# A change to a kernel

A Trainium2 kernel in raw Bass. Each change is traced through the code before it is run; then its result is given, and at the end why.

## The inputs

The reference program's inputs, by name, type and shape:

~~~text
x: float32 [1, 2048, 256]
ctx_1024: float32 [1, 1601, 256]
g_xattn: float32 [1]
g_ffn: float32 [1]
L0_xattn_Wq: float32 [256, 32]
L0_xattn_bq: float32 [32]
L0_xattn_Wk: float32 [256, 32]
L0_xattn_bk: float32 [32]
L0_xattn_Wv: float32 [256, 32]
L0_xattn_bv: float32 [32]
L0_xattn_Wo: float32 [32, 256]
L0_xattn_bo: float32 [256]
L0_ffn_router_w: float32 [256, 8]
L0_ffn_router_b: float32 [8]
L0_ffn_w1: float32 [8, 256, 1024]
L0_ffn_b1: float32 [8, 1024]
L0_ffn_w2: float32 [8, 1024, 256]
L0_ffn_b2: float32 [8, 256]
~~~

## The kernel

This version passes the check below. Parts that the changes do not touch are left out, as marked.

~~~python
from contextlib import ExitStack
import numpy as np
import concourse.bass as bass
from concourse import mybir
F32 = mybir.dt.float32
F32R = mybir.dt.float32r
BF16 = mybir.dt.bfloat16
U16 = mybir.dt.uint16
I32 = mybir.dt.int32
U32 = mybir.dt.uint32
ALU = mybir.AluOpType
ACT = mybir.ActivationFunctionType
AX = mybir.AxisListType
P = 128
S = 2048
D = 256
KEYS = 1601
NH = 8
HD = 4
# ... lines 20 to 25 left out
NC = 4
CT = QT // NC
CW = CT * P
NKT = -(-KEYS // P)
FULLKT = KEYS // P
KREST = KEYS - FULLKT * P
HG = 4
NG = NH // HG
KB = [(0, 512), (512, 512), (1024, 512), (1536, KREST)]
NKB = len(KB) * NG
MAXW = 401
MAXSTEP = 400
QUARTERS = 4
UQ = 2
UW = UQ * P
PARTS = CT // UQ
PER_CHUNK = NG * PARTS
UNITS = NC * PER_CHUNK
TILES = UQ * 2 * QUARTERS
LEAD = 4
PROBS = 6
ROW_V = 28
# ... lines 48 to 54 left out
KD = D // P
NF = FF // P
UP_BANKS = (3, 4, 7)
NT = TOPK // P
# ... lines 59 to 68 left out
C_HEAD = 389
# ... lines 70 to 73 left out
C_END = C_IOTA + P
# ... lines 75 to 96 left out
def build(nc, x, ctxt, g_x, g_f, Wq, bq, Wk, bk, Wv, bv, Wo, bo, rw, rb, w1, b1, w2, b2, cf, cdigits, out, x2d):
    x_v = x.rearrange("o (p t) d -> (o p) t d", t=QT)
    out_v = out.rearrange("o (p t) d -> (o p) t d", t=QT)
    out_rows = out.rearrange("o s d -> (o s) d")
    x2_v = x2d.rearrange("(p t) d -> p t d", t=QT)
# ... lines 102 to 105 left out
    with es:
        def sb(name, shape, dt=F32):
            return es.enter_context(nc.sbuf_tensor(name, shape, dt))
        def sem(name):
            return es.enter_context(nc.semaphore(name))
        cst = sb("cst", [P, C_END])
        digits = sb("digits", [P, STEPS, WAYS - 1, E])
        ident = cst[:, C_ID:C_ID + P]
        ident_bf = sb("ident_bf", [P, P], BF16)
# ... lines 115 to 122 left out
        b2b = sb("b2b", [P, E, D])
        w1raw = sb("w1raw", [P, KD, FF])
        w2raw = sb("w2raw", [P, NF, D])
        w1h = sb("w1h", [P, KD, FF], F32R)
        w1l = sb("w1l", [P, KD, FF], F32R)
        w2h = sb("w2h", [P, NF, D], F32R)
        w2l = sb("w2l", [P, NF, D], F32R)
# ... lines 130 to 147 stand in the diff
        mparts = ar("mparts", [P, UQ, HG, 32], BF16)
        mquart = ar("mquart", [P, 2, UQ, 2, 2, QUARTERS])
        nmax = ar("nmax", [P, UQ, HG])
        wq_sb = ar("wq_sb", [P, KD, 32])
        wk_sb = ar("wk_sb", [P, KD, 32])
        wv_sb = ar("wv_sb", [P, KD, 32])
        bias_sb = ar("bias_sb", [1, 3 * 32])
        wqr = ar("wqr", [P, KD, NG, P])
        wkr = ar("wkr", [P, KD, NG, P])
        bqkr = ar("bqkr", [1, 2 * NG, P])
        biasqk = ar("biasqk", [P, 2 * NG])
        biasneg = ar("biasneg", [P, 2 * NG])
        wo_sb = ar("wo_sb", [2 * NH * HD, D])
# ... lines 161 to 166 left out
        negmu = ar("negmu", [P, UQ])
# ... lines 168 to 178 left out
        probs = ar("probs", [P, PROBS, HG, UW])
        x2 = ar("x2", [P, CT, D])
# ... lines 181 to 209 left out
        met = sb("met", [P, 2, WAYS, E])
# ... lines 211 to 224 left out
        ps = es.enter_context(nc.psum_tensor("ps", [P, 8, 512], F32))
        PV, JOB, SPARE = 7, 2, 7
# ... lines 227 to 229 left out
        s_cst, s_wts, s_gate, s_rwts, s_b1, s_b2 = [sem(n) for n in ("consts_in", "weights_in", "gates_in", "router_in", "b1_in", "b2_in")]
        s_x = [sem(f"x_in{c}") for c in range(NC)]
        s_ctx = [sem(f"ctx_in{c}") for c in range(4)]
        s_zero, s_wrep, s_tg, s_bob, s_bf = [sem(n) for n in ("zeroed", "weights_spread", "tanh_done", "bo_scaled", "consts_cast")]
        s_biasp, s_bias = sem("bias_psum"), sem("bias_ready")
        s_ct, s_ctt, s_ctt1 = sem("ctx_transposed"), sem("ctx_taken_low_half"), sem("ctx_taken_high_half")
        s_kp = sem("k_projected")
        s_v, s_vp = sem("v_transposed"), sem("v_ready")
        s_st1, s_mv1, s_ve1, s_rs1, s_xn = [sem(n) for n in ("ln1_stats", "ln1_mean_var", "ln1_var_eps", "ln1_rstd", "ln1_out")]
# ... lines 239 to 246 stand in the diff
        s_sc, s_ex, s_pv, s_o = sem("scores"), sem("probs_ready"), sem("pv_done"), sem("o_taken")
        s_S, s_rec, s_on = sem("o_transposed"), sem("rowsum_inverse"), sem("o_normalised")
        s_N, s_Nt = sem("o_back"), sem("o_back_taken")
        s_wt = sem("wo_scaled")
        s_W, s_x1, s_X, s_Xt, s_R, s_lg = [sem(n) for n in ("wo_done", "x1_ready", "x2_transposed", "x2T_taken", "router_done", "logits")]
        s_out1, s_x2st = sem("x1_stored"), sem("x2_stored")
        s_b1p, s_b1t = sem("b1_transposed"), sem("b1_ready")
        s_dve = sem("vector_chain")
        s_rd, s_re, s_cmp, s_tot, s_gteq, s_rank = [sem(n) for n in (
            "router_shifted", "router_exp", "compared", "expert_counts", "above_and_equal", "ranks")]
        s_iota = sem("iota_spread")
        s_cs, s_ctr = sem("column_sums"), sem("logits_centred")
        s_score, s_dat = sem("router_scores"), sem("score_parts")
        s_gat = [sem(f"rows_gathered{t}") for t in range(NT)]
        s_oh, s_sl, s_slt, s_idx, s_idxt = [sem(n) for n in ("onehots", "slots", "slots_taken", "indices", "indices_taken")]
        s_ip, s_im, s_ig = sem("put_indices"), sem("middle_indices"), sem("get_indices")
        s_tr, s_th, s_tl = sem("rows_transposed"), sem("rows_high"), sem("rows_low")
        s_w1in = [sem(f"w1_in_half{h}") for h in range(2)]
        s_w2in = [sem(f"w2_in_half{h}") for h in range(2)]
        s_w1h, s_w1l, s_w2h, s_w2l = [sem(n) for n in ("w1_high", "w1_low", "w2_high", "w2_low")]
        s_hit, s_dh = sem("slot_tiles_hit"), sem("slot_data")
        s_W1, s_hf, s_hh, s_hl = sem("up_done"), sem("h_ready"), sem("h_high"), sem("h_low")
        s_dn, s_bi, s_eo, s_put = sem("down_steps"), sem("b2_added"), sem("expert_out"), sem("rows_added")
# ... lines 270 to 272 left out
        def at_least(eng, s, n):
            if isinstance(n, int) and n <= 0:
                return
            eng.wait_ge(s, n)
        def apart(eng, s, n):
            at_least(eng, s, n)
            if not isinstance(n, int):
                eng.nop(nofuse=True)
        def unit(u):
            c, r = divmod(u, PER_CHUNK)
            return c, r // PARTS, r % PARTS, r
        def tiles_by(u, i):
            if u == 0:
                return TILES + (tiles_by(1, -1) - TILES) * (i + 1) // (2 * NKT)
            return min(TILES * UNITS, TILES * (u + 1) + TILES * (i + 1 + 2 * LEAD) // (2 * NKT))
        def rows_at(b):
            return slice(NH * HD * b, NH * HD * b + NH * HD)
        def act_bank(n):
# ... lines 291 to 298 stand in the diff
        X2_AT, ROUTER_AT = ((2, 6), (2, 8)), ((2, 10), (2, 12))
        LAST = NC - 1
        HALF_O, HALF_BACK, HALF_WO, HALF_B1, HALF_X2, HALF_ROUTER = [(UNITS - 1, k) for k in (2, 3, 5, 8, 10, 12)]
        def part_of(c, half):
            return c if c < LAST else LAST + half
        def o_part(c, g, half):
            return NG * c + g + (half if (c, g) == (LAST, 1) else 0)
        def part_tiles(c, half):
            return range(CT) if c < LAST else range(UQ * half, UQ * half + UQ)
# ... lines 308 to 310 left out
        BLOCKS = [("k", j, 0) for j in range(4)] + [("q", 0, 0)] + [("k", j, 1) for j in range(4)] + [("q", 0, 1)]
        def rows_of(c, g):
            return BLOCKS.index(("q", 0, g)) + 1 if c == 0 else NKB + NG * c + g + 1
# ... lines 314 to 317 left out
        def split_rest(eng, op, n, half, w):
# ... lines 319 to 321 left out
            op.tensor_tensor(t1[:, 0:w], xf[:, half, 0:w], c1[:, 0:w], ALU.add).then_inc(s_t1, 1)
        def split_rows(eng, op, n, w, dst):
            apart(eng, s_c2, n + 1)
            op.tensor_tensor(dst, t1[:, 0:w], c2[:, 0:w], ALU.add).then_inc(s_rows, 1)
        @block.sync
        def _(sp):
            sp.sem_inc(s_x2st, 16)
            sp.dma_start(cst[:, :], cf).then_inc(s_cst, 16)
            for t, w in ((wk_sb, Wk), (wq_sb, Wq), (wv_sb, Wv)):
                sp.dma_start(t[:, :, :], w.rearrange("(k p) n -> p k n", p=P)).then_inc(s_wts, 16)
            for j, b in enumerate((bq, bk, bv)):
                sp.dma_start(bias_sb[0:1, 32 * j:32 * j + 32], b.rearrange("(o n) -> o n", o=1)).then_inc(s_wts, 16)
            for j in range(3):
                sp.dma_start(ctx_sb[:, 4 * j:4 * j + 4, :], ctx_v[:, 4 * j:4 * j + 4, :]).then_inc(s_ctx[j], 16)
                if j == 0:
                    sp.dma_start(xs[:, 0:CT, :], x_v[:, 0:CT, :]).then_inc(s_x[0], 16)
            sp.dma_start(ctx_sb[0:KREST, FULLKT, :], ctxt[0, FULLKT * P:KEYS, :]).then_inc(s_ctx[3], 16)
            for c in range(1, NC):
                sp.dma_start(xs[:, CT * c:CT * c + CT, :], x_v[:, CT * c:CT * c + CT, :]).then_inc(s_x[c], 16)
            for j, g in enumerate((g_x, g_f)):
                sp.dma_start(gates[:, j:j + 1], g.partition_broadcast(P)).then_inc(s_gate, 16)
            sp.dma_start(bob[:, :], bo.partition_broadcast(P)).then_inc(s_gate, 16)
            for b in range(2):
                sp.dma_start(wo_sb[rows_at(b), :], Wo).then_inc(s_rwts, 16)
            sp.dma_start(rw_sb[:, :, :], rw.rearrange("(k p) e -> p k e", p=P)).then_inc(s_rwts, 16)
# ... lines 347 to 367 stand in the diff
                sp.dma_start(out_v[:, t:t + UQ, :], xs[:, t:t + UQ, :]).then_inc(s_out1, 16)
                sp.wait_ge(s_x2, LAST + half + 1)
                sp.dma_start(x2_v[:, t:t + UQ, :], x2[:, UQ * half:UQ * half + UQ, :]).then_inc(s_x2st, 16)
            for e in range(1, E):
                for half in range(2):
                    n = PAIRS * (e - 1) + 2 * half + 2
                    sp.wait_ge(s_w1h, n)
                    sp.wait_ge(s_w1l, n)
                    load_w1(e, half)
                for half in range(2):
                    n = PAIRS * (e - 1) + 2 * half + 2
                    sp.wait_ge(s_w2h, n)
                    sp.wait_ge(s_w2l, n)
                    load_w2(e, half)
            sp.wait_ge(s_out1, 16 * (NC + 1))
            sp.wait_ge(s_x2st, 16 * (NC + 2))
            sp.wait_ge(s_put, 16 * NT * E)
        @block.gpsimd
        def _(pool):
# ... lines 387 to 389 left out
            nc.gpsimd.memset(bqkr[:, :, :], 0.0).then_inc(s_zero, 1)
            nc.gpsimd.memset(mparts[:, :, :, :], 0.0).then_inc(s_zero, 1)
            nc.gpsimd.memset(vp[:, :, :, :, :], 0.0).then_inc(s_zero, 1)
            pool.wait_ge(s_zero, 3)
            nc.gpsimd.memset(vp[:, :, :, :, HD:HD + 1].rearrange("p k g h d -> p (k g h) d"), 1.0).then_inc(s_zero, 1)
# ... lines 395 to 401 left out
            def rstd_2(c, half=0):
                ts = part_tiles(c, half)
                rstd(part_of(c, half), mv2[:, ts[0]:ts[-1] + 1, 1], rstd2[:, ts[0]:ts[-1] + 1], s_mv2, s_ve2, s_rs2)
            def add_rb(c):
                pool.wait_ge(s_rwts, 80)
                pool.wait_ge(s_lgr, c + 1)
                rows = lg[:, CT * c:CT * c + CT, :]
                nc.gpsimd.tensor_tensor(rows, rows, rbb[:, :].unsqueeze(1).to_broadcast([P, CT, E]), ALU.add).then_inc(s_lg, 1)
            def add_bo(c):
                apart(pool, s_xn, c + 1)
                nc.gpsimd.tensor_tensor(xs[:, bass.ts(c, CT), :], xs[:, bass.ts(c, CT), :],
                                        bob[:, :].unsqueeze(1).to_broadcast([P, CT, D]), ALU.add).then_inc(s_xb, 1)
            def add_wo(c):
                pool.wait_ge(s_xb, c + 1)
                pool.wait_ge(s_wt, 2 * (c + 1))
                rows = xs[:, CT * c:CT * c + CT, :]
                nc.gpsimd.tensor_tensor(rows, rows, x2[:, :, :], ALU.add).then_inc(s_x1, 1)
# ... lines 419 to 427 stand in the diff
            nc.gpsimd.memset(rw_pad[:, :, :], 0.0).then_inc(s_rp, 1)
            pool.wait_ge(s_rwts, 80)
            pool.wait_ge(s_rp, 1)
            nc.gpsimd.tensor_copy(rw_pad[:, :, 0:E], rw_sb[:, :, :]).then_inc(s_rp, 1)
            pool.wait_ge(s_bob, 1)
            add_bo(0)
            def ln1_apply(c):
                at_least(pool, s_T, KD * c)
                pool.wait_ge(s_rs1, c + 1)
                for t in range(CT):
                    n = CT * c + t
                    last = nc.gpsimd.tensor_scalar(xn[:, t, :], xs[:, n, :], mv1[:, n, 0:1], rstd1[:, n:n + 1],
                                                   ALU.subtract, ALU.mult)
                last.then_inc(s_xn, 1)
            def ln2_apply(c):
                at_least(pool, s_X, KD * c)
                pool.wait_ge(s_x2st, 16 * (c + 1))
                pool.wait_ge(s_rs2, c + 1)
                for t in range(CT):
                    last = nc.gpsimd.tensor_scalar(x2[:, t, :], xs[:, CT * c + t, :], mv2[:, t, 0:1], rstd2[:, t:t + 1],
# ... lines 448 to 483 left out
            pool.wait_ge(s_ve2, NC + 1)
            nc.gpsimd.tensor_tensor(rstd2[:, UQ:CT], rstd2[:, UQ:CT], mhalfp[:, 0:UQ], ALU.pow).then_inc(s_rs2, 1)
            def gather(e):
# ... lines 487 to 491 left out
                for t in range(NT):
                    nc.gpsimd.indirect_dma_start(
                        out=toks[:, t, :], out_offset=None, in_=x2d,
                        in_offset=bass.IndirectOffsetOnAxis(ap=idx_get[:, t:t + 1], axis=0)).then_inc(s_gat[t], 16)
# ... lines 496 to 519 left out
            pool.wait_ge(s_x2st, 16 * (NC + 2))
# ... lines 521 to 523 left out
            pool.wait_ge(s_out1, 16 * (NC + 1))
# ... lines 525 to 532 left out
        def _(act):
            def take(dst, src, s):
                return nc.scalar.activation(dst, src, ACT.Copy).then_inc(s, 1)
            def qk_bias(n, half, kind, g, w, bank, s_ready, cnt_ready):
# ... lines 537 to 543 left out
                nc.scalar.activation(c1[:, 0:w], ps[:, bank, 0:w], ACT.Identity, bias=biasneg[:, col:col + 1],
                                     scale=cst[:, mask:mask + 1]).then_inc(s_c1, 1)
                nc.scalar.activation(xf[:, half, 0:w], ps[:, bank, 0:w], ACT.Identity, bias=bias).then_inc(s_xf, 1)
# ... lines 547 to 555 left out
            def split_middle(n, kind, w):
                at_least(act, s_rows, n)
                act.wait_ge(s_t1, n + 1)
                mask = C_MASK + 2 * (kind == "k") + 1
                nc.scalar.activation(c2[:, 0:w], t1[:, 0:w], ACT.Copy, scale=cst[:, mask:mask + 1]).then_inc(s_c2, 1)
            act.wait_ge(s_cst, 16)
            nc.scalar.activation(ident_bf[:, :], ident, ACT.Copy).then_inc(s_bf, 1)
            def take_ctx(j):
                act.wait_ge(s_ct, KD * j + 1)
                w = KB[j][1]
                take(ctxT[:, 0, 512 * j:512 * j + w], ps[:, CTX_BANKS[KD * j % 4], 0:w], s_ctt)
            def bias_k(j):
                qk_bias(j, j % 2, "k", 0, KB[j][1], 4 + j % 2, s_kp, j + 1)
# ... lines 569 to 577 left out
            for k in range(KD):
                act.wait_ge(s_T, k + 1)
                take(xnT[:, k, :], ps[:, XN_BANKS[k], :], s_Tt)
            take_v(1, 0)
            bias_k(3)
            qk_bias(4, 2, "q", 0, CW, JOB, s_Q, 1)
            take_v(2, 0)
# ... lines 585 to 597 stand in the diff
                return act_bank(taken[0] - 1)
            for j in range(4):
# ... lines 600 to 610 stand in the diff
                step = NKT * u + kt
                act.wait_ge(s_sc, 2 * step + p + 1)
                if p == 0:
                    at_least(act, s_pv, step + 1 - PROBS)
                out_p = probs[0:w, step % PROBS, 2 * p:2 * p + 2, :].rearrange("p h q -> p (h q)")
                nc.scalar.activation(out_p, ps[0:w, next_bank(), :], ACT.Exp, scale=float(SCALE)).then_inc(s_ex, 1)
            def take_o(u):
                c, g, h, r = unit(u)
                act.wait_ge(s_pv, NKT * (u + 1))
                at_least(act, s_S, NG * (c - 1) + g + 1)
                take(osb[:, g, UW * h:UW * h + UW], ps[:, PV, 0:UW], s_o)
            def q_full(u):
# ... lines 623 to 629 stand in the diff
                at_least(act, s_X, KD * c)
                nc.scalar.activation(x2[:, odd:CT:2, :], ps[:, bank, :].rearrange("p (t d) -> p t d", d=D), ACT.Copy,
                                     scale=tg[:, 0:1]).then_inc(s_wt, 1)
            def take_N(c, half, bank):
                act.wait_ge(s_N, part_of(c, half) + 1)
                ts = part_tiles(c, half)
                a, b = P * (ts[0] // 2), P * (ts[-1] // 2) + P
                take(onT[:, a:b], ps[0:2 * NH * HD, bank, a:b], s_Nt)
            def take_X(c, k, bank):
                act.wait_ge(s_X, KD * c + k + 1)
                take(x2T[:, k, :], ps[:, bank, :], s_Xt)
            def take_X_half(half, bank):
                act.wait_ge(s_X, KD * LAST + half + 1)
                take(x2T[:, :, UW * half:UW * half + UW], ps[:, bank, :].rearrange("p (k q) -> p k q", k=KD), s_Xt)
            def take_R(c, bank):
                act.wait_ge(s_R, c + 1)
                take(lgT[:, :], ps[:, bank, 0:P], s_lt)
            def take_L(c, bank):
                act.wait_ge(s_R2, c + 1)
                take(lg[:, CT * c:CT * c + CT, :], ps[:, bank, 0:P].rearrange("p (t j) -> p t j", j=32)[:, :, 0:E], s_lgr)
# ... lines 650 to 708 left out
            for e in range(E):
# ... lines 710 to 721 left out
                for t in range(NT):
                    act.wait_ge(s_bi, NT * e + t + 1)
                    if t == 0:
                        at_least(act, s_put, 16 * NT * e)
                    nc.scalar.activation(eo[:, t, :], biased[:, t, :], ACT.Copy, scale=gall[:, e, t:t + 1]).then_inc(s_eo, 1)
        @block.vector
        def _(dve):
            chain = [0]
            def link(ins):
                chain[0] += 1
                ins.then_inc(s_dve, 1)
                dve.wait_ge(s_dve, chain[0])
# ... lines 734 to 756 stand in the diff
            nc.vector.tensor_scalar(biasneg[:, 0:NG], job[:, 0:NG], cst[:, C_MASK:C_MASK + 1], None, ALU.mult)
            nc.vector.tensor_scalar(biasneg[:, NG:2 * NG], job[:, NG:2 * NG], cst[:, C_MASK + 2:C_MASK + 3], None, ALU.mult)
            nc.vector.tensor_scalar(biasqk[:, NG:2 * NG], job[:, NG:2 * NG], cst[:, C_MASK + 4:C_MASK + 5], None,
                                    ALU.add).then_inc(s_bias, 1)
            def ln1_stats(c, t):
                if t == 0:
                    dve.wait_ge(s_x[c], 16)
                last = nc.vector.bn_stats(stats1[:, CT * c + t, :], xs[:, CT * c + t, :])
# ... lines 765 to 771 left out
            def ln1_apply_first():
                dve.wait_ge(s_rs1, 1)
                for t in range(CT):
                    last = nc.vector.tensor_scalar(xn[:, t, :], xs[:, t, :], mv1[:, t, 0:1], rstd1[:, t:t + 1], ALU.subtract, ALU.mult)
                last.then_inc(s_xn, 1)
            def ln2_stats(c, t):
                half = t // UQ if c == LAST else 0
                ts = part_tiles(c, half)
# ... lines 780 to 789 left out
            def ln2_apply_half(half):
                dve.wait_ge(s_x2st, 16 * (LAST + 1))
                dve.wait_ge(s_rs2, LAST + half + 1)
                for t in part_tiles(LAST, half):
                    last = nc.vector.tensor_scalar(x2[:, t, :], xs[:, CT * LAST + t, :], mv2[:, t, 0:1], rstd2[:, t:t + 1], ALU.subtract, ALU.mult)
                last.then_inc(s_x2, 1)
            def split(n, half, w, mask, dst):
                split_rest(dve, nc.vector, n, half, w)
                dve.wait_ge(s_t1, n + 1)
                nc.vector.tensor_scalar(c2[:, 0:w], t1[:, 0:w], cst[:, C_MASK + mask + 1:C_MASK + mask + 2], None, ALU.mult).then_inc(s_c2, 1)
                split_rows(dve, nc.vector, n, w, dst)
            def take_ctx(j):
                w = KB[j][1]
                dve.wait_ge(s_ct, KD * j + 2)
# ... lines 804 to 815 stand in the diff
            take_ctx(1)
            ln1_aggr(0)
            take_ctx(2)
            keys_split(0)
            ln1_apply_first()
            take_ctx(3)
            keys_split(1)
            keys_split(2)
            keys_split(3)
            split(4, 2, CW, 0, qrows[:, 0, 0:CW])
            taken = [0]
            def next_bank():
                taken[0] += 1
# ... lines 829 to 835 stand in the diff
                if j == TILES - 1:
                    max_parts(u)
            def max_parts(u):
# ... lines 839 to 847 stand in the diff
            def normalise(c, g, half, bank):
                n, ts = o_part(c, g, half), part_tiles(c, half) if g == 1 else range(CT)
                a, b = ts[0], ts[-1] + 1
                sums = ps[:, bank, :].rearrange("p (t h r) -> p t h r", t=CT, h=HG)
                dve.wait_ge(s_S, n + 1)
                nc.vector.reciprocal(rec[:, a:b, :], sums[:, a:b, :, HD]).then_inc(s_rec, 1)
                if g == 0:
                    at_least(dve, s_N, c)
                dve.wait_ge(s_rec, n + 1)
                nc.vector.tensor_tensor(on[:, a:b, g, :, :], sums[:, a:b, :, 0:HD],
                                        rec[:, a:b, :].unsqueeze(3).to_broadcast([P, b - a, HG, HD]), ALU.mult).then_inc(s_on, 1)
            def residual_half(half, bank):
                dve.wait_ge(s_W, LAST + half + 1)
                dve.wait_ge(s_xb, LAST + 1)
                t = CT * LAST + UQ * half
                nc.vector.scalar_tensor_tensor(xs[:, t:t + UQ, :], ps[:, bank:bank + 2, 0:D], tg[:, 0:1], xs[:, t:t + UQ, :],
                                               ALU.mult, ALU.add).then_inc(s_x1, 1)
# ... lines 865 to 882 left out
            def take_L_half(half, bank):
                dve.wait_ge(s_R, LAST + half + 1)
                t = CT * LAST + UQ * half
                nc.vector.tensor_tensor(lg[:, t:t + UQ, :], ps[:, bank, 0:UQ * E].rearrange("p (t e) -> p t e", e=E),
                                        rbb[:, :].unsqueeze(1).to_broadcast([P, UQ, E]), ALU.add).then_inc(s_lg, 1)
# ... lines 888 to 891 left out
            for n in range(TILES):
                max_tile(n)
                if n == 10:
                    dve.wait_ge(s_tg, 1)
                    nc.vector.tensor_scalar(bob[:, :], bob[:, :], tg[:, 0:1], None, ALU.mult).then_inc(s_bob, 1)
# ... lines 897 to 944 left out
            def centre_and_scale(bank):
                dve.wait_ge(s_R, LAST + 2)
                for i in range(UQ):
                    nc.vector.scalar_tensor_tensor(centred[:, i, :], colsum[:, :], negmu[:, i:i + 1], ps[:, bank, E * i:E * i + E],
                                                   ALU.mult, ALU.add).then_inc(s_ctr, 1)
                dve.wait_ge(s_rs2, NC + 1)
                for i in range(UQ):
                    dve.wait_ge(s_ctr, i + 1)
                    nc.vector.scalar_tensor_tensor(lg[:, EARLY_T + i, :], centred[:, i, :], rstd2[:, UQ + i:UQ + i + 1], rbb[:, :],
                                                   ALU.mult, ALU.add).then_inc(s_lg, 1)
            dve.wait_ge(s_lg, NC)
            dve.wait_ge(s_rows, NKB + NG * NC)
# ... lines 957 to 967 left out
            dve.wait_ge(s_mv2, NC + 1)
            nc.vector.tensor_scalar(rstd2[:, UQ:CT], mv2[:, UQ:CT, 1], EPS, None, ALU.add).then_inc(s_ve2, 1)
            link(nc.vector.tensor_scalar(negmu[:, :], mv2[:, UQ:CT, 0], -1.0, None, ALU.mult))
            centre_and_scale(2)
            dve.wait_ge(s_lg, NC + UQ)
            shift_by_max(1, EARLY_T, QT)
            shares(1, EARLY_T, QT)
            def apply_last(t):
                if t == UQ:
                    dve.wait_ge(s_x2st, 16 * (LAST + 1))
# ... lines 978 to 980 left out
            def search_step(n, src, thr_to):
# ... lines 982 to 984 left out
                for a, b in ((0, SPLIT_T), (SPLIT_T, QT)):
                    nc.vector.tensor_tensor(ge[:, :, a:b, :], src[:, a:b, :].unsqueeze(1).to_broadcast([P, WAYS - 1, b - a, E]),
                                            cand[:, :, :].unsqueeze(2).to_broadcast([P, WAYS - 1, b - a, E]), ALU.is_ge).then_inc(s_cmp, 1)
# ... lines 988 to 1020 left out
            for j, op in enumerate((ALU.is_gt, ALU.is_equal)):
                nc.vector.tensor_tensor(gteq[:, j, :].rearrange("p (e t) -> p e t", t=QT), low_e[:, :, :],
                                        tops[:, 1, :].unsqueeze(2).to_broadcast([P, E, QT]), op).then_inc(s_gteq, 1)
# ... lines 1024 to 1037 left out
            dve.wait_ge(s_out1, 16 * (NC + 1))
            dve.wait_ge(s_x2st, 16 * (NC + 2))
            dve.wait_ge(s_dat, 4)
            dve.wait_ge(s_iota, 2)
            def onehots(e, q):
# ... lines 1043 to 1045 left out
                if e < FIRST_SLOTS:
                    out, row = onehot[:, :, a:a + NT], iota_x[:, :, a:a + NT]
                    pos = pos_row[:, n:n + NT].unsqueeze(1).to_broadcast([P, P, NT])
                else:
                    out, row = by_tile[:, a:a + NT, :], iota_b[:, :].unsqueeze(1).to_broadcast([P, NT, P])
                    pos = pos_row[:, n:n + NT].unsqueeze(2).to_broadcast([P, NT, P])
                nc.vector.tensor_tensor(out, row, pos, ALU.is_equal).then_inc(s_oh, 1)
            def hits(e):
                at_least(dve, s_sl, e)
                nc.vector.tensor_tensor(hit[:, :, :], pos_tile[:, QT * e:QT * e + QT].unsqueeze(2).to_broadcast([P, QT, NT]),
                                        iota_b[:, 0:NT].unsqueeze(1).to_broadcast([P, QT, NT]), ALU.is_equal).then_inc(s_hit, 1)
                dve.wait_ge(s_hit, e + 1)
                nc.vector.tensor_tensor(dat_hit[:, :, :, :], dat[:, e, :, :].unsqueeze(2).to_broadcast([P, QT, NT, 5]),
                                        hit[:, :, :].unsqueeze(3).to_broadcast([P, QT, NT, 5]), ALU.mult).then_inc(s_dh, 1)
            ch = chain[0]
            def slots(e):
# ... lines 1062 to 1065 left out
                with nc.allow_low_precision(reason="the sum of two whole numbers below 2048 is exact"):
                    nc.vector.tensor_reduce((idx_get if e == 0 else idx_new)[:, :], got[:, :, 0:2], AX.X, ALU.add).then_inc(s_idx, 1)
                nc.vector.tensor_reduce(gsum[:, :], got[:, :, 2:5], AX.X, ALU.add).then_inc(s_slt, 1)
# ... lines 1069 to 1080 left out
            dve.wait_ge(s_b2, 16)
            for e in range(E):
# ... lines 1083 to 1100 left out
                for t in range(NT):
# ... lines 1102 to 1107 left out
                    nc.vector.tensor_tensor(biased[:, t, :], ps[:, bank, a:a + D], b2b[:, e, :], ALU.add).then_inc(s_bi, 1)
        @block.tensor
        def _(pe):
            mm = nc.tensor.matmul
# ... lines 1112 to 1121 left out
            def k_project(j, g, bank, ks=range(KD)):
                lo, w = KB[j]
# ... lines 1124 to 1129 left out
            def transpose_v(j, g, bank=PV):
                n = BLOCKS.index(("k", j, g))
                tiles, w = (4, P) if j < 3 else (1, KREST)
                pe.wait_ge(s_xf, n + 1)
# ... lines 1134 to 1167 left out
            pe.wait_ge(s_xf, 1)
# ... lines 1169 to 1174 left out
            pe.wait_ge(s_xf, 2)
# ... lines 1176 to 1180 left out
            def next_act(reader):
                n = len(act_readers)
                if n >= 3:
                    pe.wait_ge(*act_readers[n - 3])
                act_readers.append(reader)
                return act_bank(n)
            def next_dve(reader):
                n = len(dve_readers)
                if n >= 2:
                    pe.wait_ge(*dve_readers[n - 2])
                dve_readers.append(reader)
                return dve_bank(n)
# ... lines 1193 to 1229 stand in the diff
                step = NKT * u + kt
                pe.wait_ge(s_ex, 2 * (step + 1))
# ... lines 1232 to 1238 stand in the diff
                n = PER_CHUNK * c + PARTS * (g + 1)
                pe.wait_ge(s_o, n - 1 + half if (c, g) == (LAST, 1) else n)
                for t in part_tiles(c, half) if g == 1 else range(CT):
                    last = nc.tensor.transpose(ps[:, bank, P * t:P * t + P], osb[:, g, P * t:P * t + P], ident)
                last.then_inc(s_S, 1)
            def transpose_back(c, half, bank):
                pe.wait_ge(s_on, o_part(c, 1, half) + 1)
                for t in part_tiles(c, half)[::2]:
                    a = P * (t // 2)
                    last = nc.tensor.transpose(ps[0:2 * NH * HD, bank, a:a + P],
                                               on[:, t:t + 2, :, :, :].rearrange("p t g h d -> p (t g h d)"), ident)
                last.then_inc(s_N, 1)
            def wo(c, tiles, banks):
                for i, t in enumerate(tiles):
                    a = D * (i // 2)
                    last = mm(ps[:, banks[t % 2], a:a + D], onT[rows_at(t % 2), P * (t // 2):P * (t // 2) + P], wo_sb[rows_at(t % 2), :],
# ... lines 1255 to 1285 left out
            pe.wait_ge(s_vp, len(KB))
            for n in range(TILES):
# ... lines 1288 to 1290 left out
                if n in FIRST_VALUES:
                    j = FIRST_VALUES.index(n)
                    if j == 0:
                        pe.wait_ge(s_xf, 5)
# ... lines 1295 to 1300 left out
                if n == FIRST_KEYS[1]:
                    k_project(3, 1, next_act((s_xf, 9)))
                if n == FIRST_QUERIES:
                    queries = next_act((s_xf, 10))
                    q_project(0, 1, queries, (0,))
                if n == FIRST_QUERIES + 1:
                    q_project(0, 1, queries, (1,))
# ... lines 1308 to 1310 left out
            pe.wait_ge(s_rwts, 80)
            place_max(0)
            keep_busy(2)
            for u in range(UNITS):
                c, g, h, r = unit(u)
                pe.wait_ge(s_qf, u + 1)
# ... lines 1317 to 1326 stand in the diff
                        pv(u, kt - 2)
                    elif u > 0:
                        pv(u - 1, NKT - 2 + kt)
                    if kt == PLACE and u + 1 < UNITS:
                        place_max(u + 1)
                    if (r, kt) == O_THIS:
                        transpose_o(c, 0, 0, next_dve((s_on, NG * c + 1)))
                    if c > 0 and (r, kt) == O_LAST:
                        transpose_o(c - 1, 1, 0, next_dve((s_on, NG * c)))
                    if c > 0 and (r, kt) == BACK_AT:
                        transpose_back(c - 1, 0, next_act((s_Nt, c)))
                    if c > 0 and (r, kt) == WO_AT:
                        pe.wait_ge(s_Nt, c)
                        even = next_act((s_wt, 2 * (c - 1) + 1))
                        wo(c - 1, range(CT), (even, next_act((s_wt, 2 * c))))
                    if c + 1 < NC and (r, kt) in XN_AT:
                        k = XN_AT.index((r, kt))
                        transpose_xn(c + 1, k, next_act((s_Tt, KD * (c + 1) + k + 1)))
                    if c + 1 < NC and (r, kt) in Q_AT:
# ... lines 1346 to 1362 left out
                    if (u, kt) == HALF_B1:
                        pe.wait_ge(s_b1, 16)
                        nc.tensor.transpose(ps[:, next_dve((s_b1t, 1)), 0:E * NF], b1_sb[:, :],
                                            cst[0:E * NF, C_ID:C_ID + E * NF]).then_inc(s_b1p, 1)
# ... lines 1367 to 1372 left out
            pe.wait_ge(s_ex, 2 * NKT * UNITS)
# ... lines 1374 to 1385 left out
            pe.wait_ge(s_x1, NC + 1)
# ... lines 1387 to 1407 left out
            mm(ps[:, 3, P:2 * P], ones_bf[:, :], gteq[:, 0, :], start=False, stop=True, skip_group_check=True).then_inc(s_rank, 1)
# ... lines 1409 to 1482 left out
def kernel(**inputs):
# ... lines 1484 to 1490 left out
    x2d = nc.dram_tensor("x2_rows", (S, D), F32, kind="Internal").ap()
# ... lines 1492 to 1494 left out
~~~

## The check

Each version is built for the chip and then run in the instruction-level simulator with its race detector on. The run must end, and the outputs must be finite and agree with the reference within bounds. A version can fail by a data race, a semaphore race, a deadlock, NaN or inf, wrong values, a read of memory that it has not written, or a refusal by the build. The simulator fills memory that was never written with NaN and refuses most reads of bytes that still belong to an earlier tile.

## Change 1, to the kernel above

~~~diff
--- before.py
+++ after.py
@@ -130,18 +130,19 @@
         arena = ExitStack()
         def ar(name, shape, dt=F32):
             return arena.enter_context(nc.sbuf_tensor(name, shape, dt))
-        kpad = ar("kpad", [P, NG, 2, KEYS], BF16)
+        kbands = ar("kbands", [P, NG, KEYS], BF16)
+        kturned = ar("kturned", [P, NG, KEYS], BF16)
         vp = ar("vp", [P, NKT, NG, HG, 32])
         qrows = ar("qrows", [P, NG, S], BF16)
         xs = ar("xs", [P, QT, D])
-        qfull = ar("qfull", [P, NG, CW], BF16)
+        qturned = ar("qturned", [P, NG, 2, CW], BF16)
+        qfull = ar("qfull", [P, NG, 2, CW], BF16)
         xn = ar("xn", [P, CT, D])
         xnT = ar("xnT", [P, KD, CW])
         xf = ar("xf", [P, 3, CW])
         c1 = ar("c1", [P, CW], BF16)
         t1 = ar("t1", [P, CW])
         c2 = ar("c2", [P, CW], BF16)
-        krows = ar("krows", [P, 2, CW], BF16)
         osb = ar("osb", [P, NG, CW])
         rec = ar("rec", [P, CT, HG])
         on = ar("on", [P, CT, NG, HG, HD])
@@ -239,8 +240,8 @@
         s_st2, s_mv2, s_ve2, s_rs2, s_x2 = [sem(n) for n in ("ln2_stats", "ln2_mean_var", "ln2_var_eps", "ln2_rstd", "ln2_out")]
         s_xb = sem("x_plus_bo")
         s_T, s_Tt, s_Q = sem("xn_transposed"), sem("xn_taken"), sem("q_projected")
-        s_xf, s_c1, s_t1, s_c2, s_rows, s_kpad0, s_kpad1 = [sem(n) for n in (
-            "qk_biased", "qk_high", "qk_rest", "qk_middle", "qk_rows", "k_padded_group0", "k_padded_group1")]
+        s_xf, s_c1, s_t1, s_c2, s_rows = [sem(n) for n in ("qk_biased", "qk_high", "qk_rest", "qk_middle", "qk_rows")]
+        s_kup, s_kdown, s_qt = [[sem(f"{n}{i}") for i in range(k)] for n, k in (("k_turned_for_maxima", NG), ("k_turned_for_scores", NG), ("q_turned", 2 * NG))]
         s_nm, s_lgr = sem("max_negated"), sem("logits_taken")
         s_rp, s_lt, s_R2 = sem("router_weights_padded"), sem("router_taken"), sem("router_turned")
         s_mm, s_mr, s_mp, s_mpl, s_qf = [sem(n) for n in ("max_scores", "max_reduced", "max_parts", "max_placed", "q_full")]
@@ -291,8 +292,12 @@
             return n % 3
         def dve_bank(n):
             return 3 + 2 * (n % 2)
-        def band(p):
-            return slice(64 * p, 64 * p + 64)
+        def score_band(p):
+            return slice(32 * p, 32 * p + 32)
+        def max_band(b):
+            return slice(64 + 32 * b, 64 + 32 * b + 32)
+        def place_of(head):
+            return 2 * (head % 2) + head // 2
         PLACE = 10
         O_THIS, O_LAST, BACK_AT, WO_AT = (2, 4), (0, 4), (0, 7), (0, 10)
         XN_AT, Q_AT = ((0, 9), (0, 11)), ((1, 3), (1, 6))
@@ -347,21 +352,40 @@
             sp.dma_start(rbb[:, :], rb.partition_broadcast(P)).then_inc(s_rwts, 16)
             sp.dma_start(digits[:, :, :], cdigits).then_inc(s_rwts, 16)
             sp.dma_start(b1_sb[:, :], b1.rearrange("e (f p) -> (e f) p", p=P)).then_inc(s_b1, 16)
-            sp.dma_start(b2b[:, :, :], b2.rearrange("e h -> (e h)").partition_broadcast(P)).then_inc(s_b2, 16)
             def load_w1(e, half):
                 a = FF // 2 * half
                 sp.dma_start(w1raw[:, :, a:a + FF // 2], w1_v[:, e, :, a:a + FF // 2]).then_inc(s_w1in[half], 16)
             def load_w2(e, half):
                 a = NF // 2 * half
                 sp.dma_start(w2raw[:, a:a + NF // 2, :], w2_v[:, e, a:a + NF // 2, :]).then_inc(s_w2in[half], 16)
+            def turn_keys(j, g):
+                lo, w = KB[j]
+                sp.wait_ge(s_rows, BLOCKS.index(("k", j, g)) + 1)
+                sp.dma_start(kturned[64:P, g, lo:lo + w], kbands[0:64, g, lo:lo + w]).then_inc(s_kup[g], 16)
+                sp.dma_start(kturned[0:64, g, lo:lo + w], kbands[64:P, g, lo:lo + w]).then_inc(s_kdown[g], 16)
+            def turn_queries(c, g):
+                sp.wait_ge(s_rows, rows_of(c, g))
+                if c > 1:
+                    sp.wait_ge(s_mm, TILES * (PER_CHUNK * (c - 2) + PARTS * (g + 1)))
+                sp.dma_start(qturned[64:P, g, c % 2, :], qrows[0:64, g, CW * c:CW * c + CW]).then_inc(s_qt[NG * (c % 2) + g], 16)
+            for g in range(NG):
+                for j in range(4):
+                    turn_keys(j, g)
+                turn_queries(0, g)
+            sp.dma_start(b2b[:, :, :], b2.rearrange("e h -> (e h)").partition_broadcast(P)).then_inc(s_b2, 16)
             for half in range(2):
                 load_w1(0, half)
                 load_w2(0, half)
-            with sp.Fori(0, LAST) as c:
+            for g in range(NG):
+                turn_queries(1, g)
+            for c in range(LAST):
                 sp.wait_ge(s_x1, c + 1)
-                sp.dma_start(out_v[:, bass.ts(c, CT), :], xs[:, bass.ts(c, CT), :]).then_inc(s_out1, 16)
+                sp.dma_start(out_v[:, CT * c:CT * c + CT, :], xs[:, CT * c:CT * c + CT, :]).then_inc(s_out1, 16)
+                if c + 2 < NC:
+                    for g in range(NG):
+                        turn_queries(c + 2, g)
                 sp.wait_ge(s_x2, c + 1)
-                sp.dma_start(x2_v[:, bass.ts(c, CT), :], x2[:, :, :]).then_inc(s_x2st, 16)
+                sp.dma_start(x2_v[:, CT * c:CT * c + CT, :], x2[:, :, :]).then_inc(s_x2st, 16)
             for half in range(2):
                 t = CT * LAST + UQ * half
                 sp.wait_ge(s_x1, LAST + half + 1)
@@ -419,9 +443,7 @@
             rstd_1(0)
             for b, (lo, w) in enumerate(KB):
                 split_rest(pool, nc.gpsimd, 5 + b, (5 + b) % 2, w)
-                pool.wait_ge(s_kpad0, 4)
-                at_least(pool, s_kpad1, b - 1)
-                split_rows(pool, nc.gpsimd, 5 + b, w, krows[:, b % 2, 0:w])
+                split_rows(pool, nc.gpsimd, 5 + b, w, kbands[:, 1, lo:lo + w])
             split_rest(pool, nc.gpsimd, 9, 1, CW)
             split_rows(pool, nc.gpsimd, 9, CW, qrows[:, 1, 0:CW])
             rstd_1(1)
@@ -585,13 +607,6 @@
             take_v(3, 0)
             act.wait_ge(s_gate, 48)
             nc.scalar.activation(tg[:, :], gates[:, :], ACT.Tanh).then_inc(s_tg, 1)
-            def pad_k1(j):
-                lo, w = KB[j]
-                act.wait_ge(s_rows, 5 + j + 1)
-                for b in range(2):
-                    last = nc.scalar.activation(kpad[:, 1, b, lo:lo + w], krows[:, j % 2, 0:w], ACT.Copy,
-                                                scale=cst[:, C_HEAD + b:C_HEAD + b + 1])
-                last.then_inc(s_kpad1, 1)
             taken = [0]
             def next_bank():
                 taken[0] += 1
@@ -600,11 +615,9 @@
                 qk_bias(5 + j, (5 + j) % 2, "k", 1, KB[j][1], next_bank(), s_kp, 4 + j + 1)
                 if j > 0:
                     take_v(j - 1, 1, next_bank())
-                    pad_k1(j - 1)
                 split_middle(5 + j, "k", KB[j][1])
             qk_bias(9, 1, "q", 1, CW, next_bank(), s_Q, 2)
             take_v(3, 1, next_bank())
-            pad_k1(3)
             split_middle(9, "q", CW)
             def exp(u, kt, p):
                 w = kt_rows(kt)
@@ -623,7 +636,7 @@
                 c, g, h, r = unit(u)
                 act.wait_ge(s_mpl, u + 1)
                 at_least(act, s_sc, 2 * NKT * (u + 1 - PER_CHUNK))
-                take(qfull[:, g, UW * h:UW * h + UW], ps[:, next_bank(), 0:UW], s_qf)
+                take(qfull[0:64, g, :, UW * h:UW * h + UW], ps[0:64, next_bank(), :].rearrange("p (v q) -> p v q", v=2), s_qf)
             def scale_wo(c, odd, bank):
                 act.wait_ge(s_W, c + 1)
                 act.wait_ge(s_x2st, 16 * (c + 1))
@@ -734,23 +747,20 @@
             dve.wait_ge(s_cst, 16)
             dve.wait_ge(s_zero, 1)
             dve.wait_ge(s_wts, 96)
-            for w, r in ((wk_sb, wkr), (wq_sb, wqr)):
-                for k in range(KD):
-                    for g in range(NG):
-                        last = nc.vector.tensor_copy(
-                            r[:, k, g, :].rearrange("p (h j d) -> p h j d", h=HG, d=HD)[:, :, 0:6, :],
-                            w[:, k, 16 * g:16 * g + 16].rearrange("p (h d) -> p h d", d=HD).unsqueeze(2).to_broadcast([P, HG, 6, HD]))
-            for g in range(NG):
-                for k in range(KD):
-                    nc.vector.tensor_copy(wkr[:, k, g, :].rearrange("p (h r) -> p h r", h=HG)[:, :, ROW_V:],
-                                          wv_sb[:, k, 16 * g:16 * g + 16].rearrange("p (h d) -> p h d", d=HD))
-                nc.vector.tensor_copy(bqkr[:, NG + g, :].rearrange("p (h r) -> p h r", h=HG)[:, :, ROW_V:],
-                                      bias_sb[:, 64 + 16 * g:64 + 16 * g + 16].rearrange("p (h d) -> p h d", d=HD))
-            for j in range(2):
-                for g in range(NG):
-                    last = nc.vector.tensor_copy(
-                        bqkr[:, NG * j + g, :].rearrange("p (h j d) -> p h j d", h=HG, d=HD)[:, :, 0:6, :],
-                        bias_sb[:, 32 * j + 16 * g:32 * j + 16 * g + 16].rearrange("p (h d) -> p h d", d=HD).unsqueeze(2).to_broadcast([1, HG, 6, HD]))
+            def heads(a, x):
+                return a.rearrange("p n (y x d) -> p n y x d", x=2, d=HD)[:, :, :, x, :]
+            def places(a, x):
+                return a.rearrange("p n (x y j d) -> p n x y j d", x=2, y=2, d=HD)[:, :, x, :, :, :]
+            w_in, w_out = [t[:, :, :].rearrange("p k (g c) -> p (k g) c", g=NG) for t in (wk_sb, wq_sb, wv_sb)], [
+                t[:, :, :, :].rearrange("p k g r -> p (k g) r") for t in (wkr, wqr)]
+            b_in = bias_sb[:, :].rearrange("p (n c) -> p n c", c=16)
+            for x in range(2):
+                for src, dst in zip(w_in, w_out):
+                    nc.vector.tensor_copy(places(dst, x)[:, :, :, 0:6, :], heads(src, x).unsqueeze(3).to_broadcast([P, KD * NG, 2, 6, HD]))
+                nc.vector.tensor_copy(places(w_out[0], x)[:, :, :, 7, :], heads(w_in[2], x))
+                nc.vector.tensor_copy(places(bqkr[:, NG:2 * NG, :], x)[:, :, :, 7, :], heads(b_in[:, 2 * NG:3 * NG, :], x))
+                last = nc.vector.tensor_copy(places(bqkr[:, :, :], x)[:, :, :, 0:6, :],
+                                             heads(b_in, x)[:, 0:2 * NG].unsqueeze(3).to_broadcast([1, 2 * NG, 2, 6, HD]))
             last.then_inc(s_wrep, 1)
             dve.wait_ge(s_biasp, 1)
             nc.vector.tensor_copy(biasqk[:, 0:NG], job[:, 0:NG])
@@ -804,12 +814,7 @@
                 nc.vector.tensor_copy(ctxT[:, 1, 512 * j:512 * j + w], ps[:, CTX_BANKS[(KD * j + 1) % 4], 0:w]).then_inc(s_ctt1, 1)
             def keys_split(j):
                 lo, w = KB[j]
-                split(j, j % 2, w, 2, krows[:, j % 2, 0:w])
-                dve.wait_ge(s_rows, j + 1)
-                for b in range(2):
-                    last = nc.vector.tensor_scalar(kpad[:, 0, b, lo:lo + w], krows[:, j % 2, 0:w],
-                                                   cst[:, C_HEAD + b:C_HEAD + b + 1], None, ALU.mult)
-                last.then_inc(s_kpad0, 1)
+                split(j, j % 2, w, 2, kbands[:, 0, lo:lo + w])
             take_ctx(0)
             for t in range(CT):
                 ln1_stats(0, t)
@@ -829,7 +834,7 @@
                 return dve_bank(taken[0] - 1)
             def max_tile(n):
                 u, j = divmod(n, TILES)
-                t, a, kq = j // (2 * QUARTERS), j // QUARTERS % 2, j % QUARTERS
+                a, t, kq = 1 - j // (UQ * QUARTERS), j // QUARTERS % UQ, j % QUARTERS
                 dve.wait_ge(s_mm, n + 1)
                 b = next_bank()
                 nc.vector.tensor_reduce(mquart[:, u % 2, t, a, :, kq], ps[:, b:b + 2, 0:MAXW], AX.X, ALU.max).then_inc(s_mr, 1)
@@ -839,9 +844,9 @@
                 dve.wait_ge(s_mr, TILES * (u + 1))
                 at_least(dve, s_mpl, u)
                 def spread(t, row):
-                    return t[:, :, :, row].rearrange("p t (b a) -> p t a b", a=2)
+                    return t[:, :, :, row].rearrange("p t (a b) -> p t a b", a=2)
                 nc.vector.tensor_reduce(spread(mparts, KROW_M), mquart[:, u % 2, :, :, :, :], AX.X, ALU.max, negate=True)
-                nc.vector.tensor_reduce(nmax[:, :, :].rearrange("p t (b a) -> p t a b", a=2), mquart[:, u % 2, :, :, :, :], AX.X, ALU.max,
+                nc.vector.tensor_reduce(nmax[:, :, :].rearrange("p t (a b) -> p t a b", a=2), mquart[:, u % 2, :, :, :, :], AX.X, ALU.max,
                                         negate=True).then_inc(s_nm, 1)
                 dve.wait_ge(s_nm, u + 1)
                 nc.vector.tensor_tensor(mparts[:, :, :, KROW_M + 1], nmax[:, :, :], mparts[:, :, :, KROW_M], ALU.subtract).then_inc(s_mp, 1)
@@ -1193,37 +1198,45 @@
             def max_tile(n):
                 u, j = divmod(n, TILES)
                 c, g, h, r = unit(u)
-                t, a, kq = j // (2 * QUARTERS), j // QUARTERS % 2, j % QUARTERS
+                a, t, kq = 1 - j // (UQ * QUARTERS), j // QUARTERS % UQ, j % QUARTERS
                 if j == 0 and h == 0:
                     pe.wait_ge(s_rows, rows_of(c, g))
-                if n < 4:
-                    pe.wait_ge(s_kpad0, n + 1)
+                if n == 0:
                     pe.wait_ge(s_xf, 4)
-                if (c, g, h, j) == (0, 1, 0, 0):
-                    pe.wait_ge(s_kpad1, 4)
+                if a == 0 and h == 0 and j == UQ * QUARTERS:
+                    if c == 0:
+                        pe.wait_ge(s_kup[g], 64)
+                    pe.wait_ge(s_qt[NG * (c % 2) + g], 16 * (c // 2 + 1))
                 bank = next_dve((s_mr, n + 1))
-                lo, q = MAXSTEP * kq, CW * c + UW * h + P * t
+                lo, q = MAXSTEP * kq, UW * h + P * t
                 for b in range(2):
-                    last = mm(ps[:, bank + b, 0:MAXW], qrows[band(b), g, q:q + P], kpad[band(b), g, a, lo:lo + MAXW], start=True, stop=True)
+                    rows = max_band(b)
+                    queries = qrows[rows, g, CW * c + q:CW * c + q + P] if a else qturned[rows, g, c % 2, q:q + P]
+                    keys = (kbands if a else kturned)[rows, g, lo:lo + MAXW]
+                    last = mm(ps[:, bank + b, 0:MAXW], queries, keys, start=True, stop=True)
                 last.then_inc(s_mm, 1)
             def place_max(u):
                 c, g, h, r = unit(u)
                 q = CW * c + UW * h
                 pe.wait_ge(s_mp, u + 1)
                 bank = next_act((s_qf, u + 1))
-                mm(ps[:, bank, 0:UW], ident_bf[:, :], qrows[:, g, q:q + UW], start=True, stop=False, skip_group_check=True)
-                for t in range(UQ):
-                    last = mm(ps[:, bank, P * t:P * t + P], mparts[:, t, :, :].rearrange("p h r -> p (h r)"), ident_bf[:, :],
-                              start=False, stop=True, skip_group_check=True)
+                for v in range(2):
+                    mm(ps[0:64, bank, UW * v:UW * v + UW], ident_bf[:, 64 * v:64 * v + 64], qrows[:, g, q:q + UW],
+                       start=(v == 0), stop=False, skip_group_check=True)
+                    for t in range(UQ):
+                        last = mm(ps[0:64, bank, UW * v + P * t:UW * v + P * t + P], mparts[:, t, 2 * v:2 * v + 2, :].rearrange("p h r -> p (h r)"),
+                                  ident_bf[:, :], start=False, stop=True, skip_group_check=True)
                 last.then_inc(s_mpl, 1)
-            def scores(u, kt, p):
+            def scores(u, kt, p, v, bank):
                 c, g, h, r = unit(u)
                 w = kt_rows(kt)
-                bank = next_act((s_ex, 2 * (NKT * u + kt) + p + 1))
-                for b in range(2):
-                    last = mm(ps[0:w, bank, UW * b:UW * b + UW], kpad[band(p), g, b, P * kt:P * kt + w],
-                              qfull[band(p), g, UW * h:UW * h + UW], start=True, stop=True)
-                last.then_inc(s_sc, 1)
+                if (c, h, kt, p, v) == (0, 0, 0, 0, 1):
+                    pe.wait_ge(s_kdown[g], 64)
+                rows = score_band(p)
+                return mm(ps[0:w, bank, UW * v:UW * v + UW], (kturned if v else kbands)[rows, g, P * kt:P * kt + w],
+                          qfull[rows, g, v, UW * h:UW * h + UW], start=True, stop=True)
+            def score_bank(u, kt, p):
+                return next_act((s_ex, 2 * (NKT * u + kt) + p + 1))
             def pv(u, kt):
                 c, g, h, r = unit(u)
                 w = kt_rows(kt)
@@ -1232,7 +1245,7 @@
                 if kt == 0:
                     at_least(pe, s_o, u)
                 for hh in range(HG):
-                    last = mm(ps[32 * hh:32 * hh + 32, PV, 0:UW], vp[0:w, kt, g, hh, :], probs[0:w, step % PROBS, hh, :],
+                    last = mm(ps[32 * hh:32 * hh + 32, PV, 0:UW], vp[0:w, kt, g, place_of(hh), :], probs[0:w, step % PROBS, hh, :],
                               start=(kt == 0), stop=(kt == NKT - 1))
                 last.then_inc(s_pv, 1)
             def transpose_o(c, g, half, bank):
@@ -1317,10 +1330,13 @@
                 if (c, r) == (0, PARTS):
                     pe.wait_ge(s_vp, len(KB) * NG)
                 for kt in range(NKT):
+                    first, second = score_bank(u, kt, 0), score_bank(u, kt, 1)
+                    scores(u, kt, 0, 0, first)
+                    scores(u, kt, 1, 0, second)
                     for n in range(tiles_by(u, 2 * kt - 1), tiles_by(u, 2 * kt)):
                         max_tile(n)
-                    scores(u, kt, 0)
-                    scores(u, kt, 1)
+                    scores(u, kt, 0, 1, first).then_inc(s_sc, 1)
+                    scores(u, kt, 1, 1, second).then_inc(s_sc, 1)
                     for n in range(tiles_by(u, 2 * kt), tiles_by(u, 2 * kt + 1)):
                         max_tile(n)
                     if kt > 1:
~~~

### Trace

1. Hunks, in order.
- Buffers: `kpad` and `krows` go. `kbands`, `kturned` and `qturned` come, and `qfull` gains a dimension of 2.
- Semaphores: `s_kpad0/1` go. `s_kup[2]`, `s_kdown[2]` and `s_qt[4]` come.
- Helpers: `score_band`, `max_band` and `place_of` replace `band`.
- SP: `turn_keys` and `turn_queries` are added, the `b2b` load moves, and the `Fori` is unrolled.
- GpSimd: group 1 key rows go straight to `kbands`.
- ScalarE: `pad_k1` is removed; `take` into `qfull` covers 64 partitions and two column halves.
- VectorE: the weight spread is rewritten, padding is removed, `a,t` order changes in `max_tile`, and `spread` becomes `(a b)`.
- TensorE: `max_tile`, `place_max`, `scores`, `pv` and the unit loop change.

2. Space. `kpad` held 2·2·1601·2 = 12808 B; `kbands` and `kturned` hold 6404 each, 12808 together. `qturned` adds 4096, `qfull` grows by 2048, and `krows` returns 2048. The net is about +4096 B per partition. Many allocations are left out, so no total can be formed. Semaphores rise by 8−2 = 6; the printed ones number under the 256 on the core, of which some are reserved.

3. Weight spread: do shapes and head order agree? `w_in` is [P,4,16]; `heads` splits 16 into (y x d) = 2·2·4, so head = 2y+x. `places` splits 128 into (x y j d) = 2·2·8·4, so place = 2x+y. That is `place_of(head)`. Source and destination are both [P,4,2,6,4]. Slot j=7 is rows 28 to 31, which is `ROW_V`. `zip` pairs wk with `wkr` and wq with `wqr`. `b_in` entries 0..3 are bq and bk by group, 4..5 are bv, matching `bqkr` at `NG*j+g`. Four free dimensions on a copy fit the 4-D operand layout that the Trainium skill's SBUF page gives, with partitions counted separately. Covered bytes are the old ones, so the zeroed remainder is the same.

4. Does `last.then_inc(s_wrep, 1)` cover all copies? The final copy is VectorE's last in order, and its queue is strict FIFO, as the old code's single increment also needed.

5. Key rows on VectorE: the removed `dve.wait_ge(s_rows, j + 1)` sat between `split_rows(j)` and the next split. The next writer of `t1` is the same engine; `c2` is rewritten only after `s_t1` reaches n+1. The start of `split_rest` is left out. GpSimd's blocks 8 and 9 already ran back to back without a printed wait between them. `kbands` columns per block are disjoint, and 512·3+65 = 1601 covers all.

6. GpSimd lost `s_kpad0 ≥ 4` and `s_kpad1`: both guarded reuse of `krows`, which no longer exists. ScalarE's `pad_k1` and VectorE's `keys_split` were the readers there.

7. Key turning. For group 0, SP waits `s_rows` 1..4 and sends two DMAs each; `s_kup[0]` and `s_kdown[0]` each total 64 over four DMAs. TensorE waits only for 64, the full sum, so partial completions cannot satisfy it early. Group 1 waits rows 6..9. The two halves fill both 64-partition halves of `kturned`.

8. Query turning. `rows_of(0,0)`=5, `(0,1)`=10, `(1,0)`=11, `(2,0)`=13. Semaphore index is 2·(c%2)+g. Chunk 0 waits 16; chunk 2 waits 32 on the same semaphore. Could chunk 2's DMA fill chunk 0's wait? It is issued after `s_mm ≥ 16·2·(g+1)`, which TensorE reaches only after its own wait for 16 and after every read of that slot. That orders both semaphore and `qturned` reuse. Chunk 3 works alike.

9. Deadlock at start? Tile 8 of unit 0 needs `s_kup[0]`=64 and `s_qt[0]`=16, the first issued after rows 1 to 4 and the second after row 5, which need no group 1 work. SP then stalls for rows 6..10 while TensorE is free to project group 1. `b2b` is needed only before the experts, and the weight loads follow without waits.

10. Deadlock in the SP loop? At c=0: `s_x1 ≥ 1` comes after WO at unit 4, kt 10; then rows 13 and 14, whose projections are set at `Q_AT` in unit 5. Unit 7 reaches tile 8 of unit 8 when 16·(i+9)//26 exceeds 8, i=6, kt 3. The x2 store of chunk 0 now also waits for row 14. Its users are `scale_wo(1)` (`s_x2st ≥ 32`) and `ln2_apply(1)`, both after chunk 1's WO in chunk 2. Row 14 needs neither. At c=1, rows 15 and 16 belong to unit 9 onward, with `scale_wo(2)` in chunk 3. GpSimd's exact order is left out; the printed counts show no cycle. At c=2 nothing is turned.

11. `max_tile` on TensorE. j=0..7 gives a=1: partitions 64..127 of `qrows` and `kbands`, places 2+b. j=8..15 gives a=0: turned copies, places b. Start partitions 64 and 96 with K=32 are legal row tiles, and the two row tiles write `bank` and `bank+1`, different banks. The dropped `s_kpad0` waits are replaced by `s_rows ≥ 5`, which covers keys 1..4. Widths end at 1200+401 = 1601.

12. VectorE stores at `[t, a, :, kq]` with the same formula, so `(a b)` gives place 2a+b. `mparts` is thus indexed by place.

13. `place_max`: v=0 starts the bank and clears its bits on quadrants 0 and 1; v=1 has `start=False` on columns 256..511, bits clear, so it overwrites, and the maxima then add. `mparts[:, t, 2v:2v+2]` gives 64 rows at places 2v, 2v+1, matching `ident_bf[:, 64v:64v+64]`. All 512 columns of 64 partitions are written before `take` reads them into [64,2,256].

14. `scores`: (p,v) uses place 2v+p: `kbands` for v=0, `kturned[0:64]` for v=1, against `qfull[rows, g, v]`. The column is probs head 2p+v, whose place is 2v+p. `pv` takes `vp[place_of(hh)]`, hence the correct values. Row tiles 0 and 32 have their own banks; v=0 and v=1 share a bank on one row tile, disjoint columns, with nothing accumulating. The second start clears bits only.

15. Could `s_sc` rise early? It increments only on v=1, twice per kt, p=0 then p=1, and matmuls complete in order. So `2*step+p+1` and the `qfull` reuse bound stay exact.

16. Bank ring: `first, second` are taken in the old ScalarE order. Taking them before the max tiles moves waits earlier; their readers depend on TensorE work already issued, such as the previous exp or `s_qf`, not on those tiles. No new cycle appears.

17. `s_kdown[g]` is waited at (0,h=0,kt=0,p=0,v=1), before the first read of `kturned[0:64]` in units 0 and 2. The earlier v=0 reads `kbands`, already covered by the rows wait.

18. Weighing. No printed line breaks. The riskiest new access is the reused `qturned` slot, closed by `sp.wait_ge(s_mm, TILES * (PER_CHUNK * (c - 2) + PARTS * (g + 1)))`. What remains is the unseen 4 KiB of space and unseen GpSimd order. The forecast is that the version passes.

Verdict before the run: it passes the check (chance of passing: 82 in 100).

### Result

The version passed the check. It also gave the right result on a Trainium2 chip.

## Why change 1 passed

A near version failed with a semaphore race:

~~~text
SemaphoreRace: PE (I-4345) waits for semaphore $146 k_turned_for_maxima >= 64, which can be met by SP (I-78) (incremented it to 16), SP (I-81) (incremented it to 32), SP (I-84) (incremented it to 48), SP (I-87) (incremented it to 64) and also by SP (I-81) (incremented it to 32), SP (I-84) (incremented it to 48), SP (I-87) (incremented it to 64), SP (I-92) (incremented it to 80): on hardware the wait may pass after either.
~~~

From that version to this one (the hunks that bear on the fault; one other is left out):

~~~diff
--- before.py
+++ after.py
@@ -242,5 +242,5 @@
         s_T, s_Tt, s_Q = sem("xn_transposed"), sem("xn_taken"), sem("q_projected")
         s_xf, s_c1, s_t1, s_c2, s_rows = [sem(n) for n in ("qk_biased", "qk_high", "qk_rest", "qk_middle", "qk_rows")]
-        s_kup, s_kdown, s_qt = sem("k_turned_for_maxima"), sem("k_turned_for_scores"), sem("q_turned")
+        s_kup, s_kdown, s_qt = [[sem(f"{n}{i}") for i in range(k)] for n, k in (("k_turned_for_maxima", NG), ("k_turned_for_scores", NG), ("q_turned", 2 * NG))]
         s_nm, s_lgr = sem("max_negated"), sem("logits_taken")
         s_rp, s_lt, s_R2 = sem("router_weights_padded"), sem("router_taken"), sem("router_turned")
@@ -362,11 +362,11 @@
                 lo, w = KB[j]
                 sp.wait_ge(s_rows, BLOCKS.index(("k", j, g)) + 1)
-                sp.dma_start(kturned[64:P, g, lo:lo + w], kbands[0:64, g, lo:lo + w]).then_inc(s_kup, 16)
-                sp.dma_start(kturned[0:64, g, lo:lo + w], kbands[64:P, g, lo:lo + w]).then_inc(s_kdown, 16)
+                sp.dma_start(kturned[64:P, g, lo:lo + w], kbands[0:64, g, lo:lo + w]).then_inc(s_kup[g], 16)
+                sp.dma_start(kturned[0:64, g, lo:lo + w], kbands[64:P, g, lo:lo + w]).then_inc(s_kdown[g], 16)
             def turn_queries(c, g):
                 sp.wait_ge(s_rows, rows_of(c, g))
                 if c > 1:
                     sp.wait_ge(s_mm, TILES * (PER_CHUNK * (c - 2) + PARTS * (g + 1)))
-                sp.dma_start(qturned[64:P, g, c % 2, :], qrows[0:64, g, CW * c:CW * c + CW]).then_inc(s_qt, 16)
+                sp.dma_start(qturned[64:P, g, c % 2, :], qrows[0:64, g, CW * c:CW * c + CW]).then_inc(s_qt[NG * (c % 2) + g], 16)
             for g in range(NG):
                 for j in range(4):
@@ -1208,6 +1206,6 @@
                 if a == 0 and h == 0 and j == UQ * QUARTERS:
                     if c == 0:
-                        pe.wait_ge(s_kup, 64 * (g + 1))
-                    pe.wait_ge(s_qt, 16 * (NG * c + g + 1))
+                        pe.wait_ge(s_kup[g], 64)
+                    pe.wait_ge(s_qt[NG * (c % 2) + g], 16 * (c // 2 + 1))
                 bank = next_dve((s_mr, n + 1))
                 lo, q = MAXSTEP * kq, UW * h + P * t
@@ -1234,5 +1232,5 @@
                 w = kt_rows(kt)
                 if (c, h, kt, p, v) == (0, 0, 0, 0, 1):
-                    pe.wait_ge(s_kdown, 64 * (g + 1))
+                    pe.wait_ge(s_kdown[g], 64)
                 rows = score_band(p)
                 return mm(ps[0:w, bank, UW * v:UW * v + UW], (kturned if v else kbands)[rows, g, P * kt:P * kt + w],
~~~

The place most easily broken was the count TensorE waits on before reading `kturned` and `qturned`. Each DMA adds 16 to its semaphore, and the Trainium skill's DMA page says DMAs in flight together finish in no fixed order, so a total is proof only when nothing beyond the awaited DMAs can raise it before they all have.

The near version kept one `s_kup` for both groups. SP's group 0 sent four DMAs, I-78, I-81, I-84 and I-87, reaching 64; the next increment, I-92, takes it to 80 and is likely group 1's first `turn_keys`. The message names the wait `k_turned_for_maxima >= 64` and says it can be met with I-92 in place of I-78. A block of group 0's turned keys could then still be missing when the maxima read it.

Here `.then_inc(s_kup[g], 16)` and `pe.wait_ge(s_kup[g], 64)` give each group its own semaphore, with exactly four DMAs and a wait for all. `s_kdown[g]` does the same. `s_qt[NG * (c % 2) + g]` carries two DMAs, and the later is held by `sp.wait_ge(s_mm, ...)` until the earlier one's reads are done. The rule comes from the message and that page. The near version's `s_kdown` and `s_qt` waits had the same form, but the message names only the `s_kup` one.

The trace in hindsight. The forecast was right. Steps 7 and 8 decided it: full sums per group, and the chunk c DMA ordered after the wait for chunk c−2. The count in step 10, "16·(i+9)//26 exceeds 8, i=6, kt 3", is right. With `LEAD = 4` and `NKT` = 13, i+1+2·4 = i+9 is right, and unit 7 issues tile 8 of unit 8 once 16·(i+9)//26 reaches 9, first at i=6 (240//26 = 9), so the count itself stands.

The pass settles the open space total of step 2 and the GpSimd order of step 10, both of which rested on left-out lines; step 5 also leaned on the unseen start of `split_rest`.

To carry over. When a change adds DMAs that one engine waits on by count, check for each wait that no DMA beyond those awaited can raise that semaphore before they all have; give separately awaited groups their own semaphore, or order the later DMA behind the wait or behind the increments it counts.
